# A change to a kernel

A Trainium2 kernel in raw Bass. Each change is traced through the code before it is run; then its result is given, and at the end why.

## The inputs

The reference program's inputs, by name, type and shape:

~~~text
x: float32 [128, 32, 512]
cond_128: float32 [128, 128]
L0_cond_W0: float32 [128, 128]
L0_cond_b0: float32 [128]
L0_cond_W1: float32 [128, 128]
L0_cond_b1: float32 [128]
L0_cond_W2: float32 [128, 8]
L0_cond_b2: float32 [8]
L0_cond_weight: float32 [8, 32, 32, 1]
L0_cond_bias_k: float32 [8, 32]
L0_ffn_W_base: float32 [512, 512]
L0_ffn_b_base: float32 [512]
L0_ffn_W_router: float32 [8, 512]
L0_ffn_b_router: float32 [8]
L0_ffn_lora_A: float32 [8, 512, 16]
L0_ffn_lora_B: float32 [8, 16, 512]
~~~

## The kernel

This version passes the check below. Lines that stand in the diff are not repeated here, as marked.

~~~python
from contextlib import ExitStack
import concourse.bass as bass
from concourse import mybir
F32 = mybir.dt.float32
F32R = mybir.dt.float32r
ALU = mybir.AluOpType
ACT = mybir.ActivationFunctionType
AX_X = mybir.AxisListType.X
# ... lines 9 to 15 stand in the diff
    B = TOK // CH
    K = wk.shape[0] // 4
    HALF = proj.shape[1] // C // 2
    E = 8
    ER = lora_b.shape[0]
# ... lines 21 to 28 stand in the diff
    with ctx:
        def sb(name, shape, dt=F32):
            return ctx.enter_context(nc.sbuf_tensor(name, shape, dt))
        def sem(name):
            return ctx.enter_context(nc.semaphore(name))
# ... lines 34 to 43 stand in the diff
        lb_raw = sb("lb_raw", [P, D])
        lb_hi = sb("lb_hi", [P, D], F32R)
        lb_lo = sb("lb_lo", [P, D], F32R)
# ... lines 47 to 59 stand in the diff
        nmx = sb("nmx", [B, 1])
        ex = sb("ex", [B, K])
        esum = sb("esum", [B, 1])
        rsum = sb("rsum", [B, 1])
        att = sb("att", [B, K])
        att_hi = sb("att_hi", [B, K], F32R)
        att_st = sb("att_st", [B, 4, K])
        attT = sb("attT", [4 * K, B], F32R)
        abias = sb("abias", [P, TILES, 1])
        zb = sb("zb", [P, TILES, E])
        z = sb("z", [P, 2, E])
        zs = sb("zs", [P, 2, E])
        cs = sb("cs", [P, 2, E])
        tk = sb("tk", [P, 2, E])
        tau = sb("tau", [P, 2])
        wgt = sb("wgt", [P, 2, E])
        hb = sb("hb", [P, 2, ER])
# ... lines 77 to 119 stand in the diff
        z_done, zs_done, cs_done, tk_done, tau_done, wgt_done, hb_done = (sem(n) for n in ("z_done", "zs_done", "cs_done", "tk_done", "tau_done", "wgt_done", "hb_done"))
        x_t = x.rearrange("(t p) d -> t p d", p=P)
        out_t = out.rearrange("(t p) d -> t p d", p=P)
        def landed(t, p):
            return (t - p) * 8 + 16
        block = ctx.enter_context(nc.Block())
        @block.sync
        def _(sp):
            def load(t, p, first=False):
                if not first:
                    sp.wait_ge(x_in[p], landed(t, p) - 16)
                sp.dma_start(xs[:, t, :], x_t[t]).then_inc(x_in[p], 16)
            def store(t):
                sp.wait_ge(out_done, t + 1)
# ... lines 134 to 142 stand in the diff
            with sp.Fori(0, TILES - AHEAD - 1, 2) as t:
                load(t + AHEAD, 0)
                load(t + AHEAD + 1, 1)
                store(t)
                store(t + 1)
            with sp.Fori(TILES - AHEAD, TILES) as t:
                store(t)
# ... lines 150 to 179 stand in the diff
                    act.wait_ge(y_mm, t - 1)
# ... lines 181 to 229 stand in the diff
            step(TILES - 4, 0, x_more=False)
            step(TILES - 3, 1, x_more=False)
            step(TILES - 2, 0, y_more=False, x_more=False)
            step(TILES - 1, 1, y_more=False, x_more=False)
        @block.vector
# ... lines 235 to 246 stand in the diff
            nc.vector.tensor_reduce(nmx[:, :], lg[:, :], AX_X, ALU.max, negate=True).then_inc(soft, 1)
            dve.wait_ge(exp_done, 1)
            nc.vector.reciprocal(rsum[:, :], esum[:, :]).then_inc(soft, 1)
            dve.wait_ge(soft, 3)
            nc.vector.tensor_scalar(att[:, :], ex[:, :], rsum[:, :], None, ALU.mult).then_inc(soft, 1)
# ... lines 252 to 284 stand in the diff
                zh = zb[:, :, EH * h:EH * h + EH]
                nc.vector.tensor_tensor(zh, abias[:, :, :].broadcast_to([P, TILES, EH]),
                                        csum[:, h, BH + HH:HALF].unsqueeze(1).broadcast_to([P, TILES, EH]),
                                        ALU.mult).then_inc(zb_part, 1)
# ... lines 289 to 300 stand in the diff
                ps = ps_out(p)
                dve.wait_ge(proj_mm, t + 1)
                nc.vector.tensor_tensor(z[:, p, :].rearrange("p (h e) -> p h e", h=2), ps[:, :, BH + HH:HALF],
                                        zb[:, t, :].rearrange("p (h e) -> p h e", h=2), ALU.add).then_inc(z_done, 1)
                dve.wait_ge(z_done, t + 1)
                nc.vector.scalar_tensor_tensor(hb[:, p, :].rearrange("p (h n) -> p h n", h=2), csum[:, :, BH:BH + HH],
                                               abias[:, t, :], ps[:, :, BH:BH + HH],
                                               ALU.mult, ALU.add).then_inc(hb_done, 1)
                nc.vector.max(zs[:, p, :], z[:, p, :]).then_inc(zs_done, 1)
                dve.wait_ge(zs_done, t + 1)
                nc.vector.tensor_tensor_scan(cs[:, p, :], ones8[:, :], zs[:, p, :], -1.0, ALU.mult, ALU.add).then_inc(cs_done, 1)
                dve.wait_ge(cs_done, t + 1)
                nc.vector.tensor_tensor(tk[:, p, :], cs[:, p, :], inv_k, ALU.mult).then_inc(tk_done, 1)
                dve.wait_ge(tk_done, t + 1)
                nc.vector.tensor_reduce(tau[:, p:p + 1], tk[:, p, :], AX_X, ALU.max).then_inc(tau_done, 1)
                dve.wait_ge(tau_done, t + 1)
                nc.vector.tensor_scalar(wgt[:, p, :], z[:, p, :], tau[:, p:p + 1], 0.0,
                                        ALU.subtract, ALU.max).then_inc(wgt_done, 1)
                dve.wait_ge(hb_done, t + 1)
                dve.wait_ge(wgt_done, t + 1)
                nc.vector.tensor_tensor(g[:, p, :].rearrange("p (e r) -> p e r", e=E),
                                        hb[:, p, :].rearrange("p (e r) -> p e r", e=E),
                                        wgt[:, p, :].unsqueeze(2).broadcast_to([P, E, R]), ALU.mult).then_inc(g_done, 1)
            def lo_gT(t, p):
# ... lines 325 to 335 stand in the diff
                nc.vector.tensor_tensor(xs[:, t, :].rearrange("p (h n) -> p h n", h=2), ps_out(p)[:, :, 0:BH],
                                        xs[:, t, :].rearrange("p (h n) -> p h n", h=2), ALU.add).then_inc(out_done, 1)
# ... lines 338 to 346 stand in the diff
                step(t + 1, 1)
            step(LAST, 0, y_more=False)
            step(LAST + 1, 1, y_more=False)
        @block.tensor
        def _(pe):
            pe.wait_ge(cond_in, 16)
            nc.tensor.matmul(ps_h0, w0, embT, start=True, stop=True).then_inc(h0_mm, 1)
            pe.wait_ge(h0_done, 1)
# ... lines 355 to 396 stand in the diff
                    for n, (a, b) in enumerate(((y_hi, proj_hi), (y_hi, proj_lo), (y_lo, proj_hi))):
                        for h in range(2):
                            mm = nc.tensor.matmul(ps_out(p)[:, h, 0:HALF], a[:, p, c, :], b[:, c, h, :],
                                                  start=(c == 0 and n == 0), stop=(c == C - 1 and n == 2))
                return mm
            def transpose_g(t, p):
                pe.wait_ge(g_done, t + 1)
                nc.tensor.transpose(ps_gT(p), g[:, p, :], ident).then_inc(gT_mm, 1)
            def lora_out(t, p):
                pe.wait_ge(gT_lo_done, t + 1)
                for n, (a, b) in enumerate(((gT_hi, lb_hi), (gT_hi, lb_lo), (gT_lo, lb_hi))):
                    for h in range(2):
                        mm = nc.tensor.matmul(ps_out(p)[:, h, 0:BH], a[:, p, :], b[:, h * BH:(h + 1) * BH],
                                              start=False, stop=(n == 2), skip_group_check=True)
                mm.then_inc(out_mm, 1)
            def step(t, p, before=True, more=True):
                pe.wait_ge(y_lo_done, t + 1)
                if before == "far":
                    pe.wait_ge(out_done, t - 1)
                project(p, range(0, 2))
                if before:
                    transpose_g(t - 1, 1 - p)
                project(p, range(2, 3))
                if before:
                    lora_out(t - 1, 1 - p)
# ... lines 422 to 431 stand in the diff
            with pe.Fori(FIRST, LAST - 1, 2) as t:
                step(t, 0, before="far")
                step(t + 1, 1, before="far")
            step(LAST, 0, before="far", more=False)
            step(LAST + 1, 1, before="far", more=False)
            transpose_g(LAST + 1, 1)
            lora_out(LAST + 1, 1)
def kernel(x, cond_128, L0_cond_W0, L0_cond_b0, L0_cond_W1, L0_cond_b1, L0_cond_W2, L0_cond_b2, L0_cond_weight,
           L0_cond_bias_k, L0_ffn_W_base, L0_ffn_b_base, L0_ffn_W_router, L0_ffn_b_router, L0_ffn_lora_A,
           L0_ffn_lora_B):
    import numpy as np
    import concourse.bacc as bacc
    from concourse.bass_utils import run_bass_kernel_spmd
    x = np.asarray(x)
    S, ch, D = x.shape
    E, _, R = L0_ffn_lora_A.shape
    K = L0_cond_W2.shape[1]
    wbT = np.asarray(L0_ffn_W_base).T.reshape(D, 2, D // 2)
# ... lines 450 to 469 stand in the diff
    args.append(nc.dram_tensor("out_dram", (S * ch, D), F32, kind="ExternalOutput").ap())
    adaln_ffn_program(nc, *args)
    r = run_bass_kernel_spmd(nc, [arrays], core_ids=[0])
    return r.results[0]["out_dram"].reshape(S, ch, D)
~~~

## The check

Each version is built for the chip and then run in the instruction-level simulator with its race detector on. The run must end, and the outputs must be finite and agree with the reference within bounds. A version can fail by a data race, a semaphore race, a deadlock, NaN or inf, wrong values, a read of memory that it has not written, or a refusal by the build. The simulator fills memory that was never written with NaN and refuses most reads of bytes that still belong to an earlier tile.

## Change 1, to the kernel above

~~~diff
--- before.py
+++ after.py
@@ -9,7 +9,7 @@
 P = 128
 CH = 32
 SPT = P // CH
-def adaln_ffn_program(nc: bass.Bass, x, cond, wk, proj, rows, lora_b, consts, out):
+def adaln_ffn_program(nc: bass.Bass, x, cond, wk, proj, b_row, lora_b, consts, out):
     TOK, D = x.shape
     TILES = TOK // P
     C = D // P
@@ -21,8 +21,9 @@
     R = ER // E
     BH, HH, EH = D // 2, ER // 2, E // 2
     assert HALF == BH + HH + EH and ER == P
-    GB = B // 2
-    GT = TILES // 2
+    OG = P // CH
+    NG = CH // OG
+    EARLY = 8
     FIRST, LAST = 2, TILES - 2
     AHEAD = 8
     ctx = ExitStack()
@@ -34,10 +35,12 @@
         xs = sb("xs", [P, TILES, D])
         x_hi = sb("x_hi", [P, 2, D], F32R)
         x_lo = sb("x_lo", [P, 2, D], F32R)
-        mix_hi = sb("mix_hi", [P, TILES, SPT, CH], F32R)
-        mix_lo = sb("mix_lo", [P, TILES, SPT, CH], F32R)
+        agg = sb("agg", [P, TILES, 2, CH], F32R)
+        agg_f = sb("agg_f", [P, TILES, CH])
+        mixm = sb("mixm", [P, 2, 2, SPT, CH], F32R)
         y_hi = sb("y_hi", [P, 2, C, P], F32R)
         y_lo = sb("y_lo", [P, 2, C, P], F32R)
+        y_tmp = sb("y_tmp", [P, C, P])
         proj_raw = sb("proj_raw", [P, C, 2, HALF])
         proj_hi = sb("proj_hi", [P, C, 2, HALF], F32R)
         proj_lo = sb("proj_lo", [P, C, 2, HALF], F32R)
@@ -47,13 +50,14 @@
         csum = sb("csum", [P, 2, HALF])
         ones_r = sb("ones_r", [P, P], F32R)
         ones8 = sb("ones8", [P, E])
-        row_sb = sb("row_sb", [P, rows.shape[1]])
+        b_base = sb("b_base", [P, D])
+        ab_row = sb("ab_row", [P, 2, D])
+        warm = sb("warm", [P, 1])
         cond_sb = sb("cond_sb", [P, cond.shape[1]])
         const_sb = sb("const_sb", [P, consts.shape[1]])
-        wk_raw = sb("wk_raw", [4 * K, (CH + 1) * CH])
-        wk_hi = sb("wk_hi", [4 * K, (CH + 1) * CH], F32R)
-        wk_rows = sb("wk_rows", [4 * K, CH + 1, CH], F32R)
-        wk_st = sb("wk_st", [4 * K, CH + 1, SPT, CH], F32R)
+        wk_raw = sb("wk_raw", [4 * K, wk.shape[1]])
+        wk_hi = sb("wk_hi", [4 * K, wk.shape[1]], F32R)
+        wk_st = sb("wk_st", [4 * K, wk.shape[1]], F32R)
         h0 = sb("h0", [P, B])
         h1 = sb("h1", [P, B])
         lg = sb("lg", [B, K])
@@ -77,43 +81,43 @@
         g = sb("g", [P, 2, ER])
         gT_hi = sb("gT_hi", [P, 2, P], F32R)
         gT_lo = sb("gT_lo", [P, 2, P], F32R)
-        b_base = row_sb[:, 0:D]
-        b_router = row_sb[:, D:D + E]
-        b2 = row_sb[:, D + E:D + E + K]
-        embT, w0, w1 = cond_sb[:, 0:B], cond_sb[:, B:B + P], cond_sb[:, B + P:B + 2 * P]
-        w2 = cond_sb[:, B + 2 * P:B + 2 * P + K]
-        b0 = cond_sb[:, B + 2 * P + K:B + 2 * P + K + 1]
-        b1 = cond_sb[:, B + 2 * P + K + 1:B + 2 * P + K + 2]
-        ident = const_sb[:, 0:P]
-        neg_lo = const_sb[0:4 * K, P:P + 1]
-        inv_k = const_sb[:, P + 1:P + 1 + E]
+        at = 0
+        def columns(n, tile):
+            nonlocal at
+            at += n
+            return tile[:, at - n:at]
+        embT, w0, w1, w2, b2, b_router, b0, b1 = (columns(n, cond_sb) for n in (B, P, P, K, K, E, 1, 1))
+        at = 0
+        ident, inv_k, neg_lo = (columns(n, const_sb) for n in (P, E, 1))
         psA = ctx.enter_context(nc.psum_tensor("psA", [P, 4, 512], F32))
         psB = ctx.enter_context(nc.psum_tensor("psB", [P, 4, 512], F32))
-        def ps_y(p):
-            return psA[:, p, :]
+        ps_y = psA[:, 0:2, :].rearrange("p b (c m n) -> p (b c) m n", c=C // 2, m=2)
         def ps_gT(p):
             return psA[:, 2 + p, 0:P]
         def ps_out(p):
             return psB[:, 2 * p:2 * p + 2, :]
-        ps_h0, ps_h1 = psB[:, 0, 0:B], psB[:, 1, 0:B]
-        ps_lg, ps_attT = psB[:, 0, 128:128 + K], psB[0:4 * K, 1, 128:128 + B]
-        ps_abias = psB[:, 0, 256:256 + B]
-        ps_csum = psB[:, 2:4, 0:HALF]
-        ps_mix = [psA, psB]
-        cond_in, wk_in, rows_in, const_in, lb_in = (sem(n) for n in ("cond_in", "wk_in", "rows_in", "const_in", "lb_in"))
+        ps_h0, ps_h1, ps_lg = psA[:, 2, 0:B], psA[:, 3, 0:B], psA[:, 2, 128:128 + K]
+        ps_attT, ps_abias = psA[0:4 * K, 3, 128:128 + B], psA[:, 2, 256:256 + B]
+        ps_csum = psB[:, 0:2, 0:HALF]
+        ps_agg = psB[:, 2:4, :].rearrange("p c (g b) -> p (c g) b", b=B)
+        cond_in, wk_in, b_row_in, const_in, lb_in = (sem(n) for n in ("cond_in", "wk_in", "b_row_in", "const_in", "lb_in"))
         proj_in = [sem(f"proj_in{c}") for c in range(C)]
+        warm_set, exp_loaded = sem("warm_set"), sem("exp_loaded")
         x_in = [sem("x_in_even"), sem("x_in_odd")]
         stored = sem("stored")
-        ones_set, mix_zeroed = sem("ones_set"), sem("mix_zeroed")
+        ones_set = sem("ones_set")
         h0_mm, h0_done, h1_mm, h1_done, lg_mm = (sem(n) for n in ("h0_mm", "h0_done", "h1_mm", "h1_done", "lg_mm"))
-        soft, exp_done, att_stacked_hi = sem("soft"), sem("exp_done"), sem("att_stacked_hi")
+        soft, exp_done, att_stacked = sem("soft"), sem("exp_done"), sem("att_stacked")
         att_mm, attT_done, abias_mm, abias_done = (sem(n) for n in ("att_mm", "attT_done", "abias_mm", "abias_done"))
-        wk_hi_done, wk_rows_done, wk_st_done = sem("wk_hi_done"), sem("wk_rows_done"), sem("wk_st_done")
-        proj_hi_done, proj_lo_done, csum_mm, csum_done = (sem(n) for n in ("proj_hi_done", "proj_lo_done", "csum_mm", "csum_done"))
+        wk_hi_done, wk_st_done = sem("wk_hi_done"), sem("wk_st_done")
+        mixm_zeroed, agg_f_act, agg_f_dve = sem("mixm_zeroed"), sem("agg_f_act"), sem("agg_f_dve")
+        proj_hi_done, csum_mm, csum_done = (sem(n) for n in ("proj_hi_done", "csum_mm", "csum_done"))
+        proj_lo_done = [sem(f"proj_lo_done{c}") for c in range(C)]
         lb_hi_done, lb_lo_done = sem("lb_hi_done"), sem("lb_lo_done")
         zb_part, zb_done = sem("zb_part"), sem("zb_done")
-        mixm_mm, mix_hi_done, mix_lo_done = sem("mixm_mm"), sem("mix_hi_done"), sem("mix_lo_done")
+        agg_mm, agg_hi_done, agg_lo_done = sem("agg_mm"), sem("agg_hi_done"), sem("agg_lo_done")
         x_hi_done, x_lo_done, xb_done, xab_done = (sem(n) for n in ("x_hi_done", "x_lo_done", "xb_done", "xab_done"))
+        mixm_done, ab_row_done, y_tmp_done = sem("mixm_done"), sem("ab_row_done"), sem("y_tmp_done")
         y_mm, y_hi_done, y_lo_done = sem("y_mm"), sem("y_hi_done"), sem("y_lo_done")
         proj_mm, g_done, gT_mm, gT_hi_done, gT_lo_done = (sem(n) for n in ("proj_mm", "g_done", "gT_mm", "gT_hi_done", "gT_lo_done"))
         out_mm, out_done = sem("out_mm"), sem("out_done")
@@ -134,9 +138,14 @@
                 sp.dma_start(out_t[t], xs[:, t, :]).then_inc(stored, 16)
             sp.dma_start(cond_sb[:, :], cond).then_inc(cond_in, 16)
             sp.dma_start(wk_raw[:, :], wk).then_inc(wk_in, 16)
+            sp.dma_start(const_sb[:, :], consts).then_inc(const_in, 16)
             load(0, 0, first=True)
+            for c in range(C):
+                sp.dma_start(proj_raw[:, c, :, :], proj[:, c * 2 * HALF:(c + 1) * 2 * HALF]
+                             .rearrange("p (h n) -> p h n", h=2)).then_inc(proj_in[c], 16)
             load(1, 1, first=True)
             sp.dma_start(lb_raw[:, :], lora_b).then_inc(lb_in, 16)
+            sp.dma_start(b_base[:, :], b_row.broadcast_to([P, D])).then_inc(b_row_in, 16)
             with sp.Fori(2, AHEAD - 1, 2) as t:
                 load(t, 0)
                 load(t + 1, 1)
@@ -150,30 +159,41 @@
             sp.wait_ge(stored, 16 * TILES)
         @block.gpsimd
         def _(pool):
+            nc.gpsimd.memset(warm[:, :], 0.0).then_inc(warm_set, 1)
             nc.gpsimd.memset(ones_r[:, :].bitcast(F32), 1.0).then_inc(ones_set, 1)
             nc.gpsimd.memset(ones8[:, :], 1.0).then_inc(ones_set, 1)
-            nc.gpsimd.memset(mix_hi[:, :, :, :].bitcast(F32), 0.0).then_inc(mix_zeroed, 1)
-            nc.gpsimd.memset(mix_lo[:, :, :, :].bitcast(F32), 0.0).then_inc(mix_zeroed, 1)
-            def split_x(t, p, first=False):
-                pool.wait_ge(x_hi_done, t + 1)
-                if not first:
-                    pool.wait_ge(y_mm, t - 1)
+            nc.gpsimd.memset(mixm[:, :, :, :, :].bitcast(F32), 0.0).then_inc(mixm_zeroed, 1)
+            def lo_x(t, p):
                 nc.gpsimd.tensor_tensor(x_lo[:, p, :], xs[:, t, :], x_hi[:, p, :].bitcast(F32),
                                         ALU.subtract).then_inc(x_lo_done, 1)
-                nc.gpsimd.tensor_tensor(xs[:, t, :], xs[:, t, :], b_base, ALU.add).then_inc(xb_done, 1)
-            pool.wait_ge(rows_in, 16)
-            split_x(0, 0, first=True)
-            split_x(1, 1, first=True)
+            def residual(t, p):
+                nc.gpsimd.tensor_tensor(xs[:, t, :], xs[:, t, :], b_base[:, :], ALU.add).then_inc(xb_done, 1)
+                nc.gpsimd.tensor_tensor(xs[:, t, :], xs[:, t, :], ab_row[:, p, :], ALU.add).then_inc(xab_done, 1)
+            def split_and_add(t, p):
+                pool.wait_ge(x_hi_done, t + 1)
+                pool.wait_ge(y_mm, t - 1)
+                pool.wait_ge(ab_row_done, t + 1)
+                lo_x(t, p)
+                residual(t, p)
+            pool.wait_ge(x_hi_done, 1)
+            lo_x(0, 0)
+            pool.wait_ge(proj_hi_done, C)
+            nc.gpsimd.tensor_tensor(proj_lo[:, C - 1, :, :], proj_raw[:, C - 1, :, :],
+                                    proj_hi[:, C - 1, :, :].bitcast(F32), ALU.subtract).then_inc(proj_lo_done[C - 1], 1)
+            pool.wait_ge(x_hi_done, 2)
+            lo_x(1, 1)
+            pool.wait_ge(lb_hi_done, 1)
+            nc.gpsimd.tensor_tensor(lb_lo[:, :], lb_raw[:, :], lb_hi[:, :].bitcast(F32), ALU.subtract).then_inc(lb_lo_done, 1)
+            pool.wait_ge(b_row_in, 16)
+            pool.wait_ge(ab_row_done, 1)
+            residual(0, 0)
+            pool.wait_ge(ab_row_done, 2)
+            residual(1, 1)
             with pool.Fori(2, TILES - 1, 2) as t:
-                split_x(t, 0)
-                split_x(t + 1, 1)
+                split_and_add(t, 0)
+                split_and_add(t + 1, 1)
         @block.scalar
         def _(act):
-            act.dma_start(const_sb[:, :], consts).then_inc(const_in, 16)
-            act.dma_start(row_sb[:, :], rows.broadcast_to([P, rows.shape[1]])).then_inc(rows_in, 16)
-            for c in range(C):
-                act.dma_start(proj_raw[:, c, :, :], proj[:, c * 2 * HALF:(c + 1) * 2 * HALF]
-                              .rearrange("p (h n) -> p h n", h=2)).then_inc(proj_in[c], 16)
             def hi_x(t, p, first=False):
                 act.wait_ge(x_in[p], landed(t, p))
                 if not first:
@@ -181,49 +201,84 @@
                 nc.scalar.copy(x_hi[:, p, :], xs[:, t, :]).then_inc(x_hi_done, 1)
             def hi_y(t, p):
                 act.wait_ge(y_mm, t + 1)
-                nc.scalar.copy(y_hi[:, p, :, :], ps_y(p).rearrange("p (c n) -> p c n", c=C)).then_inc(y_hi_done, 1)
+                nc.scalar.copy(y_hi[:, p, :, :], ps_y[:, :, 0, :]).then_inc(y_hi_done, 1)
+            def spread_mix(t, p, first=False):
+                if not first:
+                    act.wait_ge(y_mm, t - 1)
+                for s in range(SPT):
+                    q = slice(CH * s, CH * s + CH)
+                    cp = nc.scalar.copy(mixm[q, p, :, s, :], agg[q, t, :, :].bitcast(F32))
+                cp.then_inc(mixm_done, 1)
+            def scale_csum(t, p, first=False):
+                if not first:
+                    act.wait_ge(xab_done, t - 1)
+                nc.scalar.activation(ab_row[:, p, :].rearrange("p (h n) -> p h n", h=2), csum[:, :, 0:BH],
+                                     ACT.Copy, scale=abias[:, t, :]).then_inc(ab_row_done, 1)
             def hi_gT(t, p):
                 act.wait_ge(gT_mm, t + 1)
                 nc.scalar.copy(gT_hi[:, p, :], ps_gT(p)).then_inc(gT_hi_done, 1)
+            act.wait_ge(warm_set, 1)
+            nc.scalar.activation(warm[:, :], warm[:, :], ACT.Gelu).then_inc(exp_loaded, 1)
             act.wait_ge(cond_in, 16)
             act.wait_ge(h0_mm, 1)
             nc.scalar.activation(h0[:, :], ps_h0, ACT.Gelu, bias=b0).then_inc(h0_done, 1)
-            act.wait_ge(wk_in, 16)
-            nc.scalar.copy(wk_hi[:, :], wk_raw[:, :]).then_inc(wk_hi_done, 1)
             act.wait_ge(h1_mm, 1)
             nc.scalar.activation(h1[:, :], ps_h1, ACT.Gelu, bias=b1).then_inc(h1_done, 1)
+            act.wait_ge(exp_loaded, 1)
+            nc.scalar.activation(warm[:, :], warm[:, :], ACT.Exp).then_inc(exp_loaded, 1)
             act.wait_ge(soft, 2)
             nc.scalar.activation(ex[:, :], lg[:, :], ACT.Exp, bias=nmx[:, :],
                                  accum_out=esum[:, :]).then_inc(exp_done, 1)
-            act.wait_ge(soft, 5)
-            nc.scalar.copy(att_st[:, 0:2, :], att_hi[:, :].bitcast(F32).unsqueeze(1).broadcast_to([B, 2, K])
-                           ).then_inc(att_stacked_hi, 1)
+            act.wait_ge(wk_in, 16)
+            nc.scalar.copy(wk_hi[:, :], wk_raw[:, :]).then_inc(wk_hi_done, 1)
             hi_x(0, 0, first=True)
-            hi_x(1, 1, first=True)
+            def lay_out_agg(tiles):
+                for j in range(OG // 2):
+                    for s in range(SPT):
+                        cp = nc.scalar.copy(agg_f[CH * s:CH * s + CH, tiles, :].rearrange("p t (g j) -> p j t g", j=OG)[:, j],
+                                            ps_agg[CH * j:CH * j + CH].rearrange("p g (t s) -> p s t g", s=SPT)[:, s, tiles])
+                cp.then_inc(agg_f_act, 1)
+            def hi_agg(tiles, n):
+                act.wait_ge(agg_f_act, n)
+                act.wait_ge(agg_f_dve, n)
+                nc.scalar.copy(agg[:, tiles, 0, :], agg_f[:, tiles, :]).then_inc(agg_hi_done, 1)
+            act.wait_ge(agg_mm, 1)
+            lay_out_agg(slice(0, EARLY))
+            hi_agg(slice(0, EARLY), 1)
+            act.wait_ge(mixm_zeroed, 1)
+            act.wait_ge(agg_lo_done, 1)
+            spread_mix(0, 0, first=True)
+            spread_mix(1, 1, first=True)
             for c in range(C):
                 act.wait_ge(proj_in[c], 16)
                 nc.scalar.copy(proj_hi[:, c, :, :], proj_raw[:, c, :, :]).then_inc(proj_hi_done, 1)
+            hi_x(1, 1, first=True)
+            lay_out_agg(slice(EARLY, TILES))
+            hi_agg(slice(EARLY, TILES), 2)
             act.wait_ge(lb_in, 16)
             nc.scalar.copy(lb_hi[:, :], lb_raw[:, :]).then_inc(lb_hi_done, 1)
-            def hi_mix(half):
-                act.wait_ge(mix_zeroed, 2)
-                act.wait_ge(mixm_mm, half + 1)
-                for s in range(SPT):
-                    q = slice(CH * s, CH * s + CH)
-                    src = ps_mix[half][q].rearrange("p b (o t s) -> p s t (b o)", o=8, s=SPT)[:, s]
-                    nc.scalar.copy(mix_hi[q, GT * half:GT * half + GT, s, :], src).then_inc(mix_hi_done, 1)
-            hi_mix(0)
-            hi_mix(1)
             hi_y(0, 0)
             hi_y(1, 1)
+            act.wait_ge(csum_done, 1)
+            act.wait_ge(abias_done, SPT)
+            scale_csum(0, 0, first=True)
+            scale_csum(1, 1, first=True)
             hi_x(2, 0)
+            scale_csum(2, 0)
             hi_x(3, 1)
+            scale_csum(3, 1)
+            spread_mix(2, 0)
+            spread_mix(3, 1)
+            act.wait_ge(agg_lo_done, 2)
             def step(t, p, y_more=True, x_more=True):
                 if y_more:
                     hi_y(t + 2, p)
                 if x_more:
                     hi_x(t + 4, p)
+                    scale_csum(t + 4, p)
                 hi_gT(t, p)
+                if x_more:
+                    spread_mix(t + 4, p)
             with act.Fori(0, TILES - 5, 2) as t:
                 step(t, 0)
                 step(t + 1, 1)
@@ -235,12 +290,8 @@
         def _(dve):
             dve.wait_ge(wk_hi_done, 1)
             dve.wait_ge(const_in, 16)
-            nc.vector.scalar_tensor_tensor(wk_rows[:, :, :].rearrange("p o i -> p (o i)"), wk_hi[:, :].bitcast(F32),
-                                           neg_lo, wk_raw[:, :], ALU.mult, ALU.add).then_inc(wk_rows_done, 1)
-            dve.wait_ge(wk_rows_done, 1)
-            nc.vector.tensor_copy(wk_st[:, :, :, :], wk_rows[:, :, :].unsqueeze(2).broadcast_to([4 * K, CH + 1, SPT, CH])
-                                  ).then_inc(wk_st_done, 1)
-            dve.wait_ge(rows_in, 16)
+            nc.vector.scalar_tensor_tensor(wk_st[:, :], wk_hi[:, :].bitcast(F32), neg_lo[0:4 * K], wk_raw[:, :],
+                                           ALU.mult, ALU.add).then_inc(wk_st_done, 1)
             dve.wait_ge(lg_mm, 1)
             nc.vector.tensor_tensor(lg[:, :], ps_lg, b2, ALU.add).then_inc(soft, 1)
             dve.wait_ge(soft, 1)
@@ -252,33 +303,50 @@
             dve.wait_ge(soft, 4)
             nc.vector.tensor_copy(att_hi[:, :], att[:, :]).then_inc(soft, 1)
             dve.wait_ge(soft, 5)
+            nc.vector.tensor_copy(att_st[:, 0:2, :], att_hi[:, :].bitcast(F32).unsqueeze(1).broadcast_to([B, 2, K])
+                                  ).then_inc(att_stacked, 1)
             nc.vector.tensor_tensor(att_st[:, 2:4, :], att[:, :].unsqueeze(1).broadcast_to([B, 2, K]),
                                     att_hi[:, :].bitcast(F32).unsqueeze(1).broadcast_to([B, 2, K]),
-                                    ALU.subtract).then_inc(soft, 1)
+                                    ALU.subtract).then_inc(att_stacked, 1)
             dve.wait_ge(att_mm, 1)
             nc.vector.tensor_copy(attT[:, :], ps_attT).then_inc(attT_done, 1)
-            for c in range(C):
-                dve.wait_ge(proj_hi_done, c + 1)
-                nc.vector.tensor_tensor(proj_lo[:, c, :, :], proj_raw[:, c, :, :], proj_hi[:, c, :, :].bitcast(F32),
-                                        ALU.subtract).then_inc(proj_lo_done, 1)
-            dve.wait_ge(lb_hi_done, 1)
-            nc.vector.tensor_tensor(lb_lo[:, :], lb_raw[:, :], lb_hi[:, :].bitcast(F32), ALU.subtract).then_inc(lb_lo_done, 1)
+            def lay_out_agg(tiles):
+                for j in range(OG // 2, OG):
+                    for s in range(SPT):
+                        cp = nc.vector.tensor_copy(agg_f[CH * s:CH * s + CH, tiles, :].rearrange("p t (g j) -> p j t g", j=OG)[:, j],
+                                                   ps_agg[CH * j:CH * j + CH].rearrange("p g (t s) -> p s t g", s=SPT)[:, s, tiles])
+                cp.then_inc(agg_f_dve, 1)
+            def lo_agg(tiles, n):
+                dve.wait_ge(agg_hi_done, n)
+                nc.vector.tensor_tensor(agg[:, tiles, 1, :], agg_f[:, tiles, :], agg[:, tiles, 0, :].bitcast(F32),
+                                        ALU.subtract).then_inc(agg_lo_done, 1)
+            dve.wait_ge(agg_mm, 1)
+            lay_out_agg(slice(0, EARLY))
+            lo_agg(slice(0, EARLY), 1)
             dve.wait_ge(abias_mm, 1)
             for s in range(SPT):
                 q = slice(CH * s, CH * s + CH)
                 nc.vector.tensor_copy(abias[q, :, 0], ps_abias[q].rearrange("p (t s) -> p s t", s=SPT)[:, s]).then_inc(abias_done, 1)
+            for c in range(C - 1):
+                dve.wait_ge(proj_hi_done, c + 1)
+                nc.vector.tensor_tensor(proj_lo[:, c, :, :], proj_raw[:, c, :, :], proj_hi[:, c, :, :].bitcast(F32),
+                                        ALU.subtract).then_inc(proj_lo_done[c], 1)
+            def lo_y(t, p, part):
+                if part == 0:
+                    dve.wait_ge(y_hi_done, t + 1)
+                    nc.vector.tensor_tensor(y_tmp[:, :, :], ps_y[:, :, 0, :], y_hi[:, p, :, :].bitcast(F32),
+                                            ALU.subtract).then_inc(y_tmp_done, 1)
+                else:
+                    dve.wait_ge(y_tmp_done, t + 1)
+                    nc.vector.tensor_tensor(y_lo[:, p, :, :], ps_y[:, :, 1, :], y_tmp[:, :, :], ALU.add).then_inc(y_lo_done, 1)
+            lay_out_agg(slice(EARLY, TILES))
+            lo_y(0, 0, 0)
+            lo_y(0, 0, 1)
             dve.wait_ge(csum_mm, 1)
             nc.vector.tensor_copy(csum[:, :, :], ps_csum).then_inc(csum_done, 1)
-            def lo_mix(half):
-                for s in range(SPT):
-                    q = slice(CH * s, CH * s + CH)
-                    dve.wait_ge(mix_hi_done, SPT * half + s + 1)
-                    src = ps_mix[half][q].rearrange("p b (o t s) -> p s t (b o)", o=8, s=SPT)[:, s]
-                    nc.vector.tensor_tensor(mix_lo[q, GT * half:GT * half + GT, s, :], src,
-                                            mix_hi[q, GT * half:GT * half + GT, s, :].bitcast(F32),
-                                            ALU.subtract).then_inc(mix_lo_done, 1)
-            lo_mix(0)
-            lo_mix(1)
+            lo_agg(slice(EARLY, TILES), 2)
+            lo_y(1, 1, 0)
+            lo_y(1, 1, 1)
             dve.wait_ge(abias_done, SPT)
             dve.wait_ge(csum_done, 1)
             for h in range(2):
@@ -289,12 +357,6 @@
             dve.wait_ge(zb_part, 2)
             nc.vector.tensor_tensor(zb[:, :, :], zb[:, :, :], b_router.unsqueeze(1).broadcast_to([P, TILES, E]),
                                     ALU.add).then_inc(zb_done, 1)
-            def lo_y(t, p):
-                dve.wait_ge(y_hi_done, t + 1)
-                nc.vector.tensor_tensor(y_lo[:, p, :, :], ps_y(p).rearrange("p (c n) -> p c n", c=C),
-                                        y_hi[:, p, :, :].bitcast(F32), ALU.subtract).then_inc(y_lo_done, 1)
-            lo_y(0, 0)
-            lo_y(1, 1)
             dve.wait_ge(zb_done, 1)
             dve.wait_ge(ones_set, 2)
             def route(t, p):
@@ -325,11 +387,6 @@
                 dve.wait_ge(gT_hi_done, t + 1)
                 nc.vector.tensor_tensor(gT_lo[:, p, :], ps_gT(p), gT_hi[:, p, :].bitcast(F32),
                                         ALU.subtract).then_inc(gT_lo_done, 1)
-            def residual(t):
-                dve.wait_ge(xb_done, t + 1)
-                nc.vector.scalar_tensor_tensor(xs[:, t, :].rearrange("p (h n) -> p h n", h=2), csum[:, :, 0:BH],
-                                               abias[:, t, :], xs[:, t, :].rearrange("p (h n) -> p h n", h=2),
-                                               ALU.mult, ALU.add).then_inc(xab_done, 1)
             def finish(t, p):
                 dve.wait_ge(xab_done, t + 1)
                 dve.wait_ge(out_mm, t + 1)
@@ -338,9 +395,10 @@
             def step(t, p, y_more=True):
                 route(t, p)
                 if y_more:
-                    lo_y(t + 2, p)
-                residual(t)
+                    lo_y(t + 2, p, 0)
                 lo_gT(t, p)
+                if y_more:
+                    lo_y(t + 2, p, 1)
                 finish(t, p)
             with dve.Fori(0, LAST - 1, 2) as t:
                 step(t, 0)
@@ -355,42 +413,25 @@
             nc.tensor.matmul(ps_h1, w1, h0[:, :], start=True, stop=True).then_inc(h1_mm, 1)
             pe.wait_ge(h1_done, 1)
             nc.tensor.matmul(ps_lg, h1[:, :], w2, start=True, stop=True).then_inc(lg_mm, 1)
-            pe.wait_ge(att_stacked_hi, 1)
-            pe.wait_ge(soft, 6)
+            pe.wait_ge(att_stacked, 2)
             pe.wait_ge(const_in, 16)
             nc.tensor.transpose(ps_attT, att_st[:, :, :].rearrange("b c k -> b (c k)"), ident).then_inc(att_mm, 1)
             pe.wait_ge(attT_done, 1)
             pe.wait_ge(wk_st_done, 1)
-            def mix_matrices(half):
-                for o in range(CH):
-                    mm = nc.tensor.matmul(ps_mix[half][:, o // 8, (o % 8) * GB:(o % 8) * GB + GB],
-                                          wk_st[:, o, :, :].rearrange("p s i -> p (s i)"),
-                                          attT[:, GB * half:GB * half + GB], start=True, stop=True)
-                mm.then_inc(mixm_mm, 1)
-            mix_matrices(0)
-            nc.tensor.matmul(ps_abias, wk_st[:, CH, :, :].rearrange("p s i -> p (s i)"),
-                             attT[:, :], start=True, stop=True).then_inc(abias_mm, 1)
-            pe.wait_ge(ones_set, 2)
-            for c in range(C):
-                pe.wait_ge(proj_lo_done, c + 1)
-                for part in (proj_hi, proj_lo):
-                    for h in range(2):
-                        mm = nc.tensor.matmul(ps_csum[:, h, :], ones_r[:, :], part[:, c, h, :],
-                                              start=(c == 0 and part is proj_hi), stop=(c == C - 1 and part is proj_lo))
-            mm.then_inc(csum_mm, 1)
-            pe.wait_ge(abias_done, SPT)
-            pe.wait_ge(csum_done, 1)
-            mix_matrices(1)
-            def mix(t, p):
+            for n in range(NG):
+                mm = nc.tensor.matmul(ps_agg[:, n, :], wk_st[:, n * P:(n + 1) * P], attT[:, :], start=True, stop=True)
+            mm.then_inc(agg_mm, 1)
+            nc.tensor.matmul(ps_abias, wk_st[:, NG * P:], attT[:, :], start=True, stop=True).then_inc(abias_mm, 1)
+            def mix(t, p, before=True):
+                if before:
+                    pe.wait_ge(y_lo_done, t)
+                pe.wait_ge(mixm_done, t + 1)
                 pe.wait_ge(x_lo_done, t + 1)
+                mh = mixm[:, p, :, :, :].rearrange("p h s o -> p (h s o)")
                 for c in range(C):
-                    o = ps_y(p)[:, c * P:(c + 1) * P]
                     xh, xl = x_hi[:, p, c * P:(c + 1) * P], x_lo[:, p, c * P:(c + 1) * P]
-                    ah = mix_hi[:, t, :, :].rearrange("p s o -> p (s o)")
-                    al = mix_lo[:, t, :, :].rearrange("p s o -> p (s o)")
-                    nc.tensor.matmul(o, xh, ah, start=True, stop=False)
-                    nc.tensor.matmul(o, xh, al, start=False, stop=False)
-                    mm = nc.tensor.matmul(o, xl, ah, start=False, stop=True)
+                    nc.tensor.matmul(ps_y[:, c, :, :].rearrange("p m n -> p (m n)"), xh, mh, start=True, stop=True)
+                    mm = nc.tensor.matmul(ps_y[:, c, 1, :], xl, mh[:, 0:P], start=False, stop=True, skip_group_check=True)
                 mm.then_inc(y_mm, 1)
             def project(p, chunks):
                 for c in chunks:
@@ -422,10 +463,19 @@
                 project(p, range(3, C)).then_inc(proj_mm, 1)
                 if more:
                     mix(t + 2, p)
-            pe.wait_ge(mix_lo_done, SPT)
-            mix(0, 0)
+            mix(0, 0, before=False)
+            pe.wait_ge(ones_set, 2)
+            for c in range(C):
+                pe.wait_ge(proj_lo_done[c], 1)
+                for part in (proj_hi, proj_lo):
+                    for h in range(2):
+                        mm = nc.tensor.matmul(ps_csum[:, h, :], ones_r[:, :], part[:, c, h, :],
+                                              start=(c == 0 and part is proj_hi), stop=(c == C - 1 and part is proj_lo))
+            mm.then_inc(csum_mm, 1)
             mix(1, 1)
-            pe.wait_ge(mix_lo_done, 2 * SPT)
+            pe.wait_ge(csum_done, 1)
+            pe.wait_ge(agg_f_act, 2)
+            pe.wait_ge(agg_f_dve, 2)
             pe.wait_ge(lb_lo_done, 1)
             step(0, 0, before=False)
             step(1, 1)
@@ -450,20 +500,22 @@
     la = np.asarray(L0_ffn_lora_A).transpose(1, 0, 2).reshape(D, 2, E * R // 2)
     wrT = np.asarray(L0_ffn_W_router).T.reshape(D, 2, E // 2)
     proj = np.concatenate([wbT, la, wrT], axis=2).reshape(D // 128, 128, -1).transpose(1, 0, 2).reshape(128, -1)
+    def rows(v):
+        return np.repeat(np.asarray(v)[None], 128, axis=0)
     cond = np.concatenate([np.asarray(cond_128).T, np.asarray(L0_cond_W0), np.asarray(L0_cond_W1),
-                           np.asarray(L0_cond_W2), np.asarray(L0_cond_b0)[:, None],
-                           np.asarray(L0_cond_b1)[:, None]], axis=1)
-    wk = np.concatenate([np.asarray(L0_cond_weight).reshape(K, -1), np.asarray(L0_cond_bias_k)], axis=1)
+                           np.asarray(L0_cond_W2), rows(L0_cond_b2), rows(L0_ffn_b_router),
+                           np.asarray(L0_cond_b0)[:, None], np.asarray(L0_cond_b1)[:, None]], axis=1)
+    wk = np.concatenate([np.asarray(L0_cond_weight).reshape(K, -1)] + [np.asarray(L0_cond_bias_k)] * (128 // ch), axis=1)
     wk = np.concatenate([wk] * 4, axis=0)
-    rows = np.concatenate([np.asarray(L0_ffn_b_base), np.asarray(L0_ffn_b_router), np.asarray(L0_cond_b2)])[None]
+    b_row = np.asarray(L0_ffn_b_base)[None]
     lora_b = np.asarray(L0_ffn_lora_B).reshape(E * R, D)
-    consts = np.zeros((128, 128 + 1 + E), np.float32)
+    consts = np.zeros((128, 128 + E + 1), np.float32)
     consts[:, :128] = np.eye(128, dtype=np.float32)
+    consts[:, 128:128 + E] = np.float32(1.0) / np.arange(1, E + 1, dtype=np.float32)
     for c in (1, 3):
-        consts[c * K:(c + 1) * K, 128] = -1.0
-    consts[:, 129:] = np.float32(1.0) / np.arange(1, E + 1, dtype=np.float32)
+        consts[c * K:(c + 1) * K, 128 + E] = -1.0
     arrays = {"x_in_dram": x.reshape(S * ch, D), "cond_dram": cond, "wk_dram": wk, "proj_dram": proj,
-              "rows_dram": rows, "lora_b_dram": lora_b, "consts_dram": consts}
+              "b_row_dram": b_row, "lora_b_dram": lora_b, "consts_dram": consts}
     arrays = {n: np.ascontiguousarray(a) for n, a in arrays.items()}
     nc = bacc.Bacc("TRN2", target_bir_lowering=False, num_devices=1)
     args = [nc.dram_tensor(n, a.shape, mybir.dt.from_np(a.dtype), kind="ExternalInput").ap() for n, a in arrays.items()]
~~~

### Trace

1. The diff in order.
   - Signature: `rows` becomes `b_row`. `GB`/`GT` go, `OG = 4`, `NG = 8` and `EARLY = 8` come.
   - SBUF: `mix_hi`/`mix_lo` become `agg`, `agg_f` and `mixm`. `y_tmp`, `b_base`, `ab_row` and `warm` are added, and `wk_rows` goes.
   - Operand slices of `cond_sb` and `const_sb` are recut by `columns`.
   - PSUM: `ps_y` becomes one buffer over psA banks 0 and 1. Setup outputs move to psA banks 2 and 3, `ps_csum` to psB 0 and 1, and `ps_agg` to psB 2 and 3.
   - Semaphores: `warm_set`, `exp_loaded`, `att_stacked`, `agg_*`, `mixm_*`, `ab_row_done`, `y_tmp_done` and per-chunk `proj_lo_done`.
   - Sync issues the const, proj and b_row loads.
   - Pool: `lo_x`, `residual`, the last `proj_lo` chunk and `lb_lo`.
   - Scalar: warm activations, the `wk_hi` copy moved, `lay_out_agg`, `spread_mix`, `scale_csum`.
   - Vector: `wk_st` in one instruction, `att_st` both halves, `lay_out_agg`, a two-part `lo_y`, `residual` removed.
   - Tensor: eight `ps_agg` matmuls, a paired mix matmul, csum between `mix(0)` and `mix(1)`.
   - Host: packing of the arrays.

2. Column cuts. Host `cond` is cond_128.T (B), W0 (P), W1 (P), W2 (K), b2 (K), b_router (E), b0, b1, matching `(B, P, P, K, K, E, 1, 1)`. `consts` holds the identity, then E reciprocals, then the sign at column 128 + E, matching `(P, E, 1)`. Each generator is unpacked before `at` is reset to 0. The cuts agree.

3. `ps_y`: with D = 512 and C = 4, bank b holds two c, each 2 × 128 columns. The first matmul writes 256 columns with `start=True`, then `xl` adds into m = 1 with `start=False`. For c = 1 the start clears bank 0's bits after c = 0 has had both its matmuls, so nothing later has to accumulate there. The Trainium skill's PSUM page gives that clear as bits only, over the whole bank. The sums hold.

4. Single-buffered `ps_y`: does `mix(1)` overwrite tile 0 early? `pe.wait_ge(y_lo_done, t)` with t = 1 needs `lo_y(0, 0, 1)`, which follows `y_tmp_done >= 1` and `y_hi_done >= 1`. For t = 10 the wait is 10, so tiles 0 to 9 have been read. `y_tmp` is rewritten for tile 1 only after `y_hi_done >= 2`, which needs `mix(1)` and hence the last read. Both close.

5. Start-up of Scalar and Vector, where the `wk_hi` copy changed place. Scalar now runs:
   - `act.wait_ge(warm_set, 1)` and the warm Gelu. Pool's first memset supplies this.
   - `cond_in >= 16` and `h0_mm >= 1`, then `h0`. PE issues `ps_h0` after `cond_in`, so this advances.
   - `h1_mm >= 1`, then `h1`. PE goes on to `ps_lg` and `lg_mm` reaches 1.
   - `exp_loaded >= 1` and the warm Exp, supplied by Scalar's own Gelu.
   - `act.wait_ge(soft, 2)`, then `ex`.
   - Only then `act.wait_ge(wk_in, 16)` and `nc.scalar.copy(wk_hi...).then_inc(wk_hi_done, 1)`.

6. Who raises `soft` to 2? Every printed `then_inc(soft, 1)` is on Vector: first `lg`, then `nmx`. Vector's stream opens with `dve.wait_ge(wk_hi_done, 1)`, then `const_in`, then the `wk_st` instruction. After these come `dve.wait_ge(lg_mm, 1)`, the `lg` add (soft 1), and `nmx` (soft 2).

7. Can `wk_hi_done` come from anywhere else? Its only increment is the Scalar copy. The removed lines had that copy between `h0` and `h1`, before `act.wait_ge(soft, 2)`, so the old order fed Vector in time. In the new order Scalar stands at `soft >= 2` with `soft = 0`, and Vector stands at `wk_hi_done >= 1` with `wk_hi_done = 0`. Each engine takes its own stream in order, so neither reaches the increment the other needs. The cycle involves no loop, load timing or unprinted increment.

8. The rest of the machine at that point. PE has issued `ps_lg` and waits at `att_stacked >= 2`, both increments being Vector's. Pool finishes its memsets and waits at `x_hi_done >= 1`, behind Scalar's blocked stream. Sync can issue early loads but stops at a `store`, on `out_done`. Nobody frees the pair.

9. Does anything earlier fail first? Before the stall run DMAs into separate buffers, four memsets, two Gelus, the warm Exp and three matmuls. `warm` is set before its Gelu, and the Exp waits for `exp_loaded`. `ps_h0` and `ps_lg` share psA bank 2, but `ps_lg` is written after `h1_done`, itself after `h0`'s read. Before the stall `ps_h1` is alone in bank 3. No unordered access appears here.

10. Pool's `residual`: `xs` is written by the `b_base` add and read by the `ab_row` add with no wait on `xb_done` between. Is that a race? Both touch the same partitions, and the GPSIMD page of the Trainium skill warns of partitions that a different core wrote; here each core rereads only its own. Whether the detector would still object is not settled by the lines. It cannot matter first, since Pool never gets past `x_hi_done >= 1`.

11. `ab_row` reuse: `scale_csum(2, 0)` waits `xab_done >= 1`, so `residual(0, 0)` has read slot 0; at t = 10 it waits 9, covering tile 8. `mixm` slot 0 for tile 2 waits `y_mm >= 1`, after `mix(0)` read it. Both are sound.

12. Build refusal: Pool's new operands are all SBUF, matmul widths are at most 324 columns within one bank, and the `agg_f` copies start at partitions 0, 32, 64 and 96. Nothing printed forces a refusal.

13. Weighing: the cycle Scalar at `soft >= 2`, Vector at `wk_hi_done >= 1` is certain on every schedule and is met before any tile is processed. The unwaited Pool pair is only possible and lies behind it. The forecast is a deadlock in start-up.

Verdict before the run: it deadlocks (chance of passing: 2 in 100).

### Result

The version deadlocked.

~~~text
DeadlockException: Deadlock detected!
simulate(): machine quiescent with 21 timeline(s) still parked — deadlock:
  core 0 I-1031: parked on SemWait { wait: SyncWait { sync_type: semaphore, id: 162, ant_name: Some("out_done"), wait_mode: sem_ge_reg, wait_value: None, wait_reg: Some("SP_tmp_133") }, receive_overhead_ns: 0 }
  core 0 I-192: parked on SemWait { wait: SyncWait { sync_type: semaphore, id: 146, ant_name: Some("x_hi_done"), wait_mode: sem_ge_imm, wait_value: Some(1), wait_reg: None }, receive_overhead_ns: 35 }
  core 0 I-255: parked on SemWait { wait: SyncWait { sync_type: semaphore, id: 120, ant_name: Some("soft"), wait_mode: sem_ge_imm, wait_value: Some(2), wait_reg: None }, receive_overhead_ns: 8 }
[cut]
~~~

## Trying a fix

Steps 5 to 7 found this. I-255, parked on `soft` for 2, is the Scalar wait they name; Vector's `wk_hi_done` wait is beyond the cut. The repair must let Vector raise `soft` first, so `wk_st` moves below `att_st`, keeping Scalar's new order.

~~~diff
--- before.py
+++ after.py
@@ -289,8 +289,4 @@
         @block.vector
         def _(dve):
-            dve.wait_ge(wk_hi_done, 1)
-            dve.wait_ge(const_in, 16)
-            nc.vector.scalar_tensor_tensor(wk_st[:, :], wk_hi[:, :].bitcast(F32), neg_lo[0:4 * K], wk_raw[:, :],
-                                           ALU.mult, ALU.add).then_inc(wk_st_done, 1)
             dve.wait_ge(lg_mm, 1)
             nc.vector.tensor_tensor(lg[:, :], ps_lg, b2, ALU.add).then_inc(soft, 1)
@@ -309,4 +305,8 @@
                                     att_hi[:, :].bitcast(F32).unsqueeze(1).broadcast_to([B, 2, K]),
                                     ALU.subtract).then_inc(att_stacked, 1)
+            dve.wait_ge(wk_hi_done, 1)
+            dve.wait_ge(const_in, 16)
+            nc.vector.scalar_tensor_tensor(wk_st[:, :], wk_hi[:, :].bitcast(F32), neg_lo[0:4 * K], wk_raw[:, :],
+                                           ALU.mult, ALU.add).then_inc(wk_st_done, 1)
             dve.wait_ge(att_mm, 1)
             nc.vector.tensor_copy(attT[:, :], ps_attT).then_inc(attT_done, 1)
~~~

Vector now reaches `soft` 2 from `lg_mm` alone, Scalar passes its Exp and copies `wk_hi`, and Vector then builds `wk_st` before PE needs it. `lg_mm` still orders the `b2` read after `cond_in`. The main risk is what the stall hid, above all Pool's `ab_row` add, which reads `xs` after the `b_base` add with no wait on `xb_done`. Each core rereads only its own partitions, so a pass is likelier. Chance of passing: 77 in 100.

The patched version failed with a data race.

~~~text
RaceCondition: Single-core race (core 0)
READ(xs) without proper synchronization with prior op WRITE(xs) which is Pool instruction #14, but this READ is only synchronized with Pool instructions through #12.
Prior Instruction I-201 :  PL TensorTensor wait:S[ab_row_done]>=1 out=[dt.float32@xs_set:[[16384, 128], [1, 512]]] in=[dt.float32@xs_set:[[16384, 128], [1, 512]], dt.float32@b_base_set:[[512, 128], [1, 512]]] op=AluOpType.add  update:S[xb_done]++1
Current Instruction I-202 :  PL TensorTensor out=[dt.float32@xs_set:[[16384, 128], [1, 512]]] in=[dt.float32@xs_set:[[16384, 128], [1, 512]], dt.float32@ab_row_set:[[1024, 128], [1, 512]]] op=AluOpType.add  update:S[xab_done]++1
~~~

### A second try, on top of the first

The first fault is gone: Pool ran past `x_hi_done` into `residual`, so the first cause held, and a fault it hid now shows. I-201 is `residual(0, 0)`'s `b_base` add, which writes `xs` and raises `xb_done`. I-202 is the `ab_row` add, which reads that `xs`. I-201 is Pool instruction #14, and the read is synchronised only through #12. Change 1 moved this second add from Vector, where `dve.wait_ge(xb_done, t + 1)` guarded it, to Pool without that wait; step 10 left the pair open. A repair has to make the second add wait for the first. `xb_done` rises once per tile, in tile order, so `t + 1` counts tile `t`. Inside `residual`, one line covers tiles 0 and 1 and the loop.

~~~diff
--- before.py
+++ after.py
@@ -169,4 +169,5 @@
             def residual(t, p):
                 nc.gpsimd.tensor_tensor(xs[:, t, :], xs[:, t, :], b_base[:, :], ALU.add).then_inc(xb_done, 1)
+                pool.wait_ge(xb_done, t + 1)
                 nc.gpsimd.tensor_tensor(xs[:, t, :], xs[:, t, :], ab_row[:, p, :], ALU.add).then_inc(xab_done, 1)
             def split_and_add(t, p):
~~~

The wait orders every `ab_row` add after the `b_base` add of its tile, and it cannot deadlock, since that add is already issued ahead of it on Pool. `finish` waits on `xab_done`, so its read of `xs` is covered too. What remains is a later fault, in the steady loop's single `ps_y` and `y_tmp` or in left-out waits. The printed chains of `y_hi_done`, `y_tmp_done`, `y_lo_done` and `y_mm` close, so a pass is likely. Chance of passing: 86 in 100.

The patched version passed the check.

The pass confirms both cures together: the `wk_st` move breaks the cycle and the `xb_done` wait orders the `xs` pair. Neither hunk was passed alone, and the patched version was not run on a chip. Try 1's "so a pass is likelier" proved wrong. Given up: `wk_st` no longer comes ahead of Vector's softmax work. Scalar's copy could instead go back before its `soft` wait.

## Why change 1 failed

The deciding rule comes from the code: an increment placed behind a wait in one in-order stream cannot feed an engine that needs that increment before it can satisfy the wait. Before the change, Scalar's `wk_hi` copy stood between `h0` and `h1`, ahead of the `soft` wait. A chip would hang too: each engine has its own instruction stream, synchronized only through semaphores, and no other increment exists. A chip was not run.

The second rule comes from the run: the race detector does not take program order on Pool as ordering a read after a write of the same bytes, even where each core rereads its own partitions. The check asks for a semaphore wait or an explicit drain that orders the read after the write. No run shows that a chip would misread this pair: the warning that step 10 cites is about partitions written by a different core. On a chip the added wait may therefore change no value, while the `wk_st` move removes a hang that a chip would meet. Before the change the add of the scaled sum stood on Vector, behind such a wait.

The trace in hindsight. The forecast was right. Steps 5 to 7 decided it. Step 9 is false in "two Gelus": three run before the stall, the one on `warm`, the one into `h0` and the one into `h1`. The miscount does not touch the forecast. The result settles Pool's place in step 8. Step 10's doubt is settled by the first try: the detector does object to the `xs` pair, once the deadlock is gone. The patched version has `pool.wait_ge(xb_done, t + 1)` between the two adds.

To carry over. When an instruction that feeds another engine is moved later in its stream, list the waits it now stands behind and check that none of them needs, directly or through another engine, an increment that comes only after the fed engine's wait on that instruction. When an instruction moves to another engine, take the wait that guarded its inputs along, even if the producer runs on that same engine.
